# A change to a kernel

A Trainium2 kernel in Tile for eight cores. Each change is traced through the code before it is run; then its result is given, and at the end why.

## The inputs

From the reference program:

~~~python
kernel_name = 'mk_xattn_ffn_d1_seqx_r4_7a5432'
~~~

The reference program's inputs, by name, type and shape, before any split over the cores:

~~~text
x: bfloat16 [32, 112, 256]
ctx_768: bfloat16 [32, 375, 192]
L0_xattn_ln1_g: bfloat16 [256]
L0_xattn_ln1_b: bfloat16 [256]
L0_xattn_ln2_g: bfloat16 [192]
L0_xattn_ln2_b: bfloat16 [192]
L0_xattn_Wq: bfloat16 [256, 256]
L0_xattn_bq: bfloat16 [256]
L0_xattn_Wk: bfloat16 [192, 256]
L0_xattn_bk: bfloat16 [256]
L0_xattn_Wv: bfloat16 [192, 256]
L0_xattn_bv: bfloat16 [256]
L0_xattn_Wo: bfloat16 [256, 256]
L0_xattn_bo: bfloat16 [256]
L0_ffn_gate_w: bfloat16 [8, 256]
L0_ffn_lb_bias: bfloat16 [8]
L0_ffn_expert_gate_w: bfloat16 [8, 128, 256]
L0_ffn_expert_up_w: bfloat16 [8, 128, 256]
L0_ffn_expert_down_w: bfloat16 [8, 256, 128]
L0_ffn_shared_gate_w: bfloat16 [256, 256]
L0_ffn_shared_up_w: bfloat16 [256, 256]
L0_ffn_shared_down_w: bfloat16 [256, 256]
~~~

## The kernel

This version passes the check below. Parts that the changes do not touch are left out, as marked.

~~~python
from concourse import bass, mybir
from concourse.libnrt import PhysicalAddress, logical_to_physical_core_id
from concourse.kernels.custom_comms.operand import get_peer_info
from concourse.masks import make_identity
F32 = mybir.dt.float32
F32R = mybir.dt.float32r
BF = mybir.dt.bfloat16
FP16 = mybir.dt.float16
ALU = mybir.AluOpType
ACT = mybir.ActivationFunctionType
AX = mybir.AxisListType
PE, DVE, ACTE, POOL = (
    mybir.EngineType.PE, mybir.EngineType.DVE, mybir.EngineType.Activation, mybir.EngineType.Pool,
# ... lines 14 to 16 left out
NEG = -1.0e30
# ... lines 18 to 27 left out
class Bank:
    def __init__(self):
        self.t = None
    def f(self, p, n, lo=0):
        return self.t[:p, lo : lo + n]
# ... lines 33 to 46 stand in the diff
            if k in self.writer:
                deps.add(self.writer[k])
            elif not isinstance(k, Bank):
                raise KeyError(k)
        for k in w:
            if k in self.writer:
                deps.add(self.writer[k])
            deps.update(self.readers.get(k, ()))
        for k in r:
            self.readers.setdefault(k, []).append(i)
# ... lines 57 to 136 stand in the diff
    ) as pp, tc.tile_pool(name="dram", bufs=1, space=bass.MemoryType.DRAM) as dp, tc.manual_schedule(
        engines={PE, DVE, ACTE, POOL, mybir.EngineType.SP}
    ):
        def sb(shape, dt, name):
            return cp.tile(shape, dt, name=name)
# ... lines 142 to 149 stand in the diff
            op("ACT", cost, fn, r, w, **k)
        def pool(cost, fn, r, w, **k):
            op("POOL", cost, fn, r, w, **k)
        def sp(fn, r, w, **k):
            op("SP", 400, fn, r, w, **k)
        xs = sb([L, NB, D], BF, "xs")
        wq = sb([128, 2, 256], BF, "wq")
        wk = sb([96, 2, 256], BF, "wk")
        cx = sb([T, NB, 3, DK], BF, "cx")
        vg = sb([2, 128], BF, "vg")
        vr = sb([6, 128], BF, "vr")
        vr2 = sb([2, 96], BF, "vr2")
        g2b = sb([128, DK], BF, "g2b")
        wv = sb([96, 2, 256], BF, "wv")
        wo = sb([128, 2, 256], BF, "wo")
        bo = sb([1, 256], BF, "bo")
        ew = sb([128, 3, 256], BF, "ew")
        gw = sb([8, 256], BF, "gw")
        lb = sb([L, 8], BF, "lb")
        sw = sb([128, 3, 2, 256], BF, "sw")
        zb = sb([128, 512], BF, "zb")
        tiny = sb([1, 1], F32, "tiny")
        mhalf = sb([128, 4], F32, "mhalf")
        ones_b = sb([1, 128], BF, "ones_b")
        ones_f = sb([128, 128], F32, "ones_f")
        idb = sb([128, 128], BF, "idb")
# ... lines 176 to 190 left out
        cmv = sb([T, NB * 3, 2], F32, "cmv")
        crs = sb([T, NB * 3], F32, "crs")
        cT = sb([96, NB, 2, T, 3], BF, "cT")
# ... lines 194 to 196 left out
        cb = sb([8, DK], F32, "cb")
        cbs = sb([8, 1], F32, "cbs")
        cbh = sb([8, DK], BF, "cbh")
        cbw = sb([8, DK], BF, "cbw")
        xsh = sb([L, NB, 2, 2, 2], BF, "xsh")
        sdr = sb([8, NB * L], BF, "sdr")
        qkh = sb([96, 2, NB * L], BF, "qkh")
        qkl = sb([96, 2, NB * L], BF, "qkl")
        x1 = sb([L, NB, D], F32, "x1")
        x1mv = sb([L, NB, 2], F32, "x1mv")
        x1r = sb([L, NB], F32, "x1r")
        xfT = sb([128, 4, NB * L], FP16, "xfT")
        lg = sb([L, NB, 8], F32, "lg")
# ... lines 210 to 226 stand in the diff
        gwT = sb([128, 2, 8], BF, "gwT")
        swT = sb([128, 2, 768], BF, "swT")
        wall = sb([128, 8, 768], BF, "wall")
        xc = sb([L, NB, D], F32, "xc")
        ewT = sb([128, 768], BF, "ewT")
# ... lines 232 to 238 left out
        sall = sb([8, 16], F32, "sall")
# ... lines 240 to 244 left out
        bst = per([L, 6], F32, "bst")
        cst = [per([T, 6], F32, f"cst{t}_") for t in range(3)]
        Ss, mxs, Es, dens, rdens = (
            per([L, 375], F32, "S"), per([L, 1], F32, "mx"), per([L, 375], FP16, "E"), per([L, 1], F32, "den"),
            per([L, 1], F32, "rden"),
# ... lines 250 to 256 stand in the diff
        nc.sync.dma_start(out=wq[:], in_=ins[A + "Wq"].rearrange("(k p) e -> p k e", p=128))
        nc.scalar.dma_start(out=wk[:], in_=ins[A + "Wk"].rearrange("(k p) e -> p k e", p=96))
        nc.sync.dma_start(out=vg[:], in_=row("ln1_g", 128))
        nc.sync.dma_start(out=g2b[:], in_=ins[A + "ln2_g"].rearrange("(o d) -> o d", o=1).to_broadcast([128, DK]))
        nc.scalar.dma_start(out=xs[:], in_=ins["x"].rearrange("b p d -> p b d"))
        for b in range(NB):
            nc.sync.dma_start(out=cx[:, b], in_=ins["ctx_768"][b].rearrange("(p t) d -> p t d", t=3))
        nc.sync.dma_start(out=ew[:, 0], in_=ins[Fk + "expert_gate_w"][0])
        nc.sync.dma_start(out=ew[:, 1], in_=ins[Fk + "expert_up_w"][0])
        nc.sync.dma_start(
            out=ew[:, 2].rearrange("p (a i) -> p a i", a=2),
            in_=ins[Fk + "expert_down_w"][0].rearrange("(a p) i -> p a i", p=128),
        )
        nc.sync.dma_start(out=wv[:], in_=ins[A + "Wv"].rearrange("(k p) e -> p k e", p=96))
        nc.sync.dma_start(out=wo[:], in_=ins[A + "Wo"].rearrange("(k p) e -> p k e", p=128))
        nc.sync.dma_start(out=bo[:], in_=ins[A + "bo"].rearrange("(o d) -> o d", o=1))
        nc.sync.dma_start(out=gw[:], in_=ins[Fk + "gate_w"][:, :])
        nc.sync.dma_start(out=lb[:], in_=ins[Fk + "lb_bias"].rearrange("(o e) -> o e", o=1).to_broadcast([L, 8]))
        for i, n in enumerate(["shared_gate_w", "shared_up_w", "shared_down_w"]):
# ... lines 276 to 292 stand in the diff
        def hilo(dst, full, rk, wk_):
            dve(70, lambda: V.tensor_copy(dst[:, 0], full), [rk], [wk_ + "h"])
            dve(72, lambda: V.tensor_tensor(dst[:, 1], full, dst[:, 0], op=ALU.subtract), [rk, wk_ + "h"], [wk_ + "l"])
        def keep_warm(n, at=0):
            b = Bank()
# ... lines 298 to 304 stand in the diff
        dve(
            70,
            lambda: V.tensor_reduce(rmask[:], idb[:8, 4:8], axis=AX.X, op=ALU.add, negate=True), ["idb"], ["rmask"],
        )
        def tr_w(src, rows, key):
            b = Bank()
            def f():
                p = b.h(128, 4 * rows).rearrange("p (e r) -> p e r", e=2)
                for e in range(2):
                    for k in range(2):
                        P.transpose(
                            p[:, e, k * rows : (k + 1) * rows], src[:, k, e * 128 : (e + 1) * 128], idb[:rows, :rows]
                        )
            pe(4 * rows, f, [key, "idb"], [b])
            return b
        b1 = tr_w(wq, 128, "wq")
        dve(331, lambda: V.tensor_copy(wqT[:].rearrange("p e r -> p (e r)"), b1.h(128, 512)), [b1], ["wqT"])
        b2 = tr_w(wk, 96, "wk")
        dve(265, lambda: V.tensor_copy(wkT[:].rearrange("p e r -> p (e r)"), b2.h(128, 384)), [b2], ["wkT"])
        b3 = Bank()
        pe(128, lambda: P.transpose(b3.h(128, 2), vg[:], idb[:2, :2]), ["vg", "idb"], [b3])
        dve(67, lambda: V.tensor_copy(gT[:], b3.h(128, 2)), [b3], ["gT"])
        dve(67, lambda: V.tensor_copy(vb3[:, :, 0], b3.h(128, 2)), [b3], ["vb3g"])
        bm = Bank()
        def f():
            p = bm.f(128, 384).rearrange("p (k d) -> p k d", k=2)
            for k in range(2):
                for e in range(2):
                    P.matmul(
                        p[:, k], lhsT=wqT[:, e, k * 128 : (k + 1) * 128], rhs=wkT[:, e, :], start=(e == 0), stop=(e == 1)
                    )
        pe(768, f, ["wqT", "wkT"], [bm])
        bx = Bank()
        def f():
            p = bx.h(128, 896).rearrange("p (k n) -> p k n", k=2)
# ... lines 340 to 346 stand in the diff
        for b in range(NB):
            dve(75, lambda b=b: V.bn_aggr(xmv[:, b, :], bst[b][:]), [f"bst{b}"], [f"xmv{b}"])
        for k in range(2):
            dve(
                329,
                lambda k=k: V.scalar_tensor_tensor(
                    Ma[:, k], bm.f(128, DK, k * DK), gT[:, k : k + 1], g2b[:], op0=ALU.mult, op1=ALU.mult,
                    accum_out=mrs[:, k : k + 1],
                ),
                [bm, "gT", "g2b"], [f"Ma{k}"],
            )
        dve(70, lambda: V.tensor_scalar(mrs[:], mrs[:], -1.0 / DK, None, op0=ALU.mult), ["Ma0", "Ma1"], ["mrs"])
        for k in range(2):
            act(
                347, lambda k=k: S.activation(Mhl[:, 0, k], Ma[:, k], ACT.Identity, bias=mrs[:, k : k + 1]),
                [f"Ma{k}", "mrs"], [f"Mh{k}"],
            )
        for k in range(2):
            dve(
                329,
                lambda k=k: V.scalar_tensor_tensor(
                    Mhl[:, 1, k], Ma[:, k], mrs[:, k : k + 1], Mhl[:, 0, k], op0=ALU.add, op1=ALU.subtract
# ... lines 369 to 390 left out
        def f():
            for e in range(2):
                for k in range(2):
                    P.matmul(
                        bu.f(128, 2, 2 * e), lhsT=wq[:, k, e * 128 : (e + 1) * 128], rhs=vb3[:, k, 0:2],
                        start=(k == 0), stop=(k == 1),
                    )
# ... lines 398 to 408 left out
        def f():
            for n, (h, e) in enumerate(((0, 0), (1, 0), (0, 1), (1, 1))):
                P.matmul(
                    br.f(8, DK), lhsT=uhl[:, h, e].rearrange("p c u -> p (c u)"), rhs=wkT[:, e, :], start=(n == 0),
                    stop=(n == 3),
                )
# ... lines 415 to 425 left out
        dve(
            269,
            lambda: V.scalar_tensor_tensor(cbw[:], cbh[:], rmask[:], cb[:], op0=ALU.mult, op1=ALU.add),
            ["cbf", "cbh", "rmask"], ["cbw"],
        )
        bs = Bank()
        def f():
            for b in range(NB):
                P.matmul(
                    bs.f(8, L, b * L), lhsT=xsh[:, b].rearrange("p c h u -> p (c h u)"), rhs=idb[:L, :L], start=True,
                    stop=True,
                )
        pe(448, f, ["xshh", "xshl", "idb"], [bs])
        act(424, lambda: S.copy(sdr[:], bs.f(8, 448)), [bs, "tab0"], ["sdr"])
        for j in range(2):
            bq = Bank()
            def mm(h, j=j, bq=bq):
                for k in range(2):
                    P.matmul(
                        bq.f(96, 448), lhsT=Mhl[:, h, k, j * 96 : (j + 1) * 96], rhs=xT[:, k, :],
                        start=(h == 0 and k == 0), stop=False,
                    )
            def kk(j=j, bq=bq):
# ... lines 449 to 455 stand in the diff
                [bq, f"qkh{j}"], [f"qkl{j}"],
            )
        for b in range(NB):
            sl = slice(b * 3, b * 3 + 3)
            bc = Bank()
            def f(b=b, bc=bc):
                p = bc.h(96, 768).rearrange("p (j t k) -> p j t k", j=2, t=3)
# ... lines 463 to 514 stand in the diff
                lambda b=b: nc.sync.dma_start(
                    out=rb_[b][:], in_=rdr[b].rearrange("(o p) t -> o (p t)", o=1).to_broadcast([L, 375])
                ),
                [f"rdr{b}"], [f"rbc{b}"],
            )
        be = Bank()
        def f():
            p = be.h(128, 768)
            for m in range(3):
                for k in range(2):
                    o = m * 256 + k * 128
                    P.transpose(p[:, o : o + 128], ew[:, m, k * 128 : (k + 1) * 128], idb[:])
        pe(768, f, ["ew", "idb"], [be])
        act(691, lambda: S.copy(ewT[:], be.h(128, 768)), [be, "tab0"], ["ewT"])
        def share():
            with tc.collective(replica_groups=RG, shared_outs=[wall[:]], sems=1) as cc:
                (recv,) = cc.sems
                inc = cc.remote_dma_broadcast_einops(wall[:], ewT[:], remote_sem=recv, repeat="R p f -> S p R f")
                cc.wait_inc(recv, inc, acquire=[wall[:]])
        pool(100, share, ["ewT"], ["wall_"])
        op("X", 7500, None, ["wall_"], ["wall"])
        bt = tr_w(wv, 96, "wv")
        for e in range(2):
            dve(
                329,
                lambda e=e: V.scalar_tensor_tensor(
                    wg[:, e], bt.h(128, 384)[:, e * DK : (e + 1) * DK], 1.0, g2b[:], op0=ALU.mult, op1=ALU.mult,
                    accum_out=wgs[:, e : e + 1],
# ... lines 543 to 562 left out
        def f():
            for k in range(2):
                n = 0
                for h in range(2):
                    for e in range(2):
                        P.matmul(
                            bo_.f(96, 256, k * 256), lhsT=wgh[:, h, e, k * 96 : (k + 1) * 96], rhs=wo[:, e, :],
                            start=(n == 0), stop=(n == 3),
                        )
                        n += 1
# ... lines 573 to 575 left out
        def f():
            for e in range(2):
                for k in range(2):
                    P.matmul(
                        b6.f(128, 1, e), lhsT=wv[:, k, e * 128 : (e + 1) * 128], rhs=v2T[:, k : k + 1],
                        start=(k == 0), stop=(k == 1),
                    )
# ... lines 583 to 586 left out
        def f():
            p = b7.f(L, 256)
            for e in range(2):
                for h in range(2):
                    P.matmul(
                        p, lhsT=vhl[:, h, e : e + 1].to_broadcast([128, L]), rhs=wo[:, e, :],
                        start=(e == 0 and h == 0), stop=False,
                    )
            P.matmul(p, lhsT=ones_b[:, :L], rhs=bo[:], start=False, stop=True)
# ... lines 596 to 599 left out
                623, lambda b=b: G.tensor_tensor(xc[:, b], xs[:, b], cvo[:], op=ALU.add), ["xs", "cvo"], [f"xc{b}"]
            )
        b8 = Bank()
        def f():
            for k in range(2):
                P.transpose(b8.h(128, 16)[:, 8 * k : 8 * k + 8], gw[:, k * 128 : (k + 1) * 128], idb[:8, :8])
        pe(256, f, ["gw", "idb"], [b8])
        dve(73, lambda: V.tensor_copy(gwT[:].rearrange("p k e -> p (k e)"), b8.h(128, 16)), [b8], ["gwT"])
        for s in range(2):
            b9 = Bank()
            def f(s=s, b9=b9):
                p = b9.h(128, 768)
                for m in range(2):
                    for k in range(2):
                        o = m * 256 + k * 128
                        P.transpose(p[:, o : o + 128], sw[:, m, s, k * 128 : (k + 1) * 128], idb[:])
                for a in range(2):
                    o = 512 + a * 128
                    P.transpose(p[:, o : o + 128], sw[:, 2, a, s * 128 : (s + 1) * 128], idb[:])
            pe(768, f, ["sw", "idb"], [b9])
            act(691, lambda s=s, b9=b9: S.copy(swT[:, s], b9.h(128, 768)), [b9, "tab0"], [f"swT{s}"])
        for b in range(NB):
            q = slice(b * L, (b + 1) * L)
            c0 = Bank()
            def f(b=b, q=q, c0=c0, qs=(qkh, qkl)):
                n = 0
                for qq in qs:
                    for j in range(2):
                        P.matmul(
                            c0.f(L, 375), lhsT=qq[:, j, q], rhs=cT[:, b, j].rearrange("p k t -> p (k t)"),
# ... lines 630 to 636 stand in the diff
                    out=Ss[b][:], in0=c0.f(L, 375), in1=rb_[b][:], scale=xr16[:, b : b + 1], scalar=-3.0e38,
                    op0=ALU.mult, op1=ALU.max, accum_out=mxs[b][:],
                ),
                [c0, f"rbc{b}", "xr16"], [f"S{b}"],
            )
            dve(69, lambda b=b: V.tensor_scalar(mxs[b][:], mxs[b][:], -1.0, None, op0=ALU.mult), [f"S{b}"], [f"mx{b}"])
            act(
                592, lambda b=b: S.activation(Es[b][:].rearrange("l (t k) -> l k t", t=3), Ss[b][:].rearrange("l (k t) -> l k t", t=3), ACT.Exp, bias=mxs[b][:], accum_out=dens[b][:]),
                [f"S{b}", f"mx{b}"], [f"E{b}"],
            )
            dve(75, lambda b=b: V.reciprocal(rdens[b][:], dens[b][:]), [f"E{b}"], [f"rden{b}"])
            c1 = Bank()
            def f(b=b, c1=c1):
                p = c1.h(T, 336, FP16)
                for t in range(3):
                    P.transpose(p[:, t * L : (t + 1) * L], Es[b][:, t * T : (t + 1) * T], idh[:L, :L])
            pe(336, f, [f"E{b}", "idh"], [c1])
            dve(
                419,
                lambda b=b, c1=c1: V.tensor_tensor(
                    ETs[b][:], c1.h(T, 336, FP16).rearrange("p (t l) -> p t l", t=3),
                    crs[:, b * 3 : b * 3 + 3].unsqueeze(2).to_broadcast([T, 3, L]), op=ALU.mult,
                ),
                [c1, f"crs{b}"], [f"ET{b}"],
            )
            c2 = Bank()
            def f(b=b, c2=c2):
                for j in range(2):
                    for t in range(3):
                        P.matmul(
                            c2.f(96, L, j * L), lhsT=cx[:, b, t, j * 96 : (j + 1) * 96], rhs=ETs[b][:, t],
                            start=(t == 0), stop=(t == 2),
                        )
            pe(672, f, [f"ET{b}", f"cx{b}"], [c2])
            act(238, lambda b=b, c2=c2: S.copy(PTs[b][:].rearrange("p j l -> p (j l)"), c2.f(96, 224)), [c2], [f"PT{b}"])
            c3 = Bank()
# ... lines 673 to 679 stand in the diff
                    x1[:, b], c3.f(L, D), rdens[b][:], xc[:, b], op0=ALU.mult, op1=ALU.add
                ),
                [c3, f"rden{b}", f"xc{b}"], [f"x1{b}"],
            )
# ... lines 684 to 708 stand in the diff
                for h, t in enumerate((xfh, xfl)):
                    for k in range(2):
                        P.transpose(
                            c4.h(128, 448, FP16)[:, (2 * h + k) * L : (2 * h + k + 1) * L],
                            t[b][:, k * 128 : (k + 1) * 128], idh[:L, :L],
                        )
            pe(448, f, [f"xfh{b}", f"xfl{b}", "idh"], [c4])
            act(
                424,
                lambda q=q, c4=c4: S.copy(xfT[:, :, q], c4.h(128, 448, FP16).rearrange("p (k l) -> p k l", k=4)), [c4],
                [f"xfT{b}"],
            )
            if b % 2 == 0:
                c5 = Bank()
            def f(b=b, q=q, c5=c5):
                for k in range(4):
                    P.matmul(
                        c5.f(L, 8, 8 * (b % 2)), lhsT=xfT[:, k, q], rhs=gwT[:, k % 2], start=(k == 0), stop=(k == 3)
                    )
            pe(330, f, [f"xfT{b}", "gwT"], [c5])
            if b % 2 == 0:
                continue
            h = b // 2
            bs_ = slice(2 * h, 2 * h + 2)
            hq = slice(h * HW, (h + 1) * HW)
            dve(
                80,
                lambda c5=c5, bs_=bs_: V.tensor_tensor(
                    lg[:, bs_], c5.f(L, 16).rearrange("p (b e) -> p b e", b=2),
                    lb[:].unsqueeze(1).to_broadcast([L, 2, 8]), op=ALU.add,
                ),
                [c5, "lb"], [f"lg{h}"],
            )
            def f(h=h):
                for i in range(2):
                    V.max(m8[:, 2 * h + i], lg[:, 2 * h + i])
            dve(154, f, [f"lg{h}"], [f"m8{h}"])
            dve(
                80,
                lambda bs_=bs_: V.tensor_tensor(
                    ws[:, bs_, 1], lg[:, bs_], m8[:, bs_, 1:2].to_broadcast([L, 2, 8]), op=ALU.is_ge
# ... lines 750 to 771 stand in the diff
            w2 = wd[:, 2 * h : 2 * h + 2]
            wsh = ws[:, 2 * h : 2 * h + 2]
            act(120, lambda h=h, g=g: S.activation(g, lg[:, 2 * h : 2 * h + 2], ACT.Tanh, scale=0.5), [f"lg{h}", "tab1"], [f"th{h}"])
            dve(75, lambda g=g: V.tensor_scalar(g, g, 0.5, 0.5, op0=ALU.mult, op1=ALU.add), [f"th{h}"], [f"sg_{h}"])
            dve(80, lambda g=g, wsh=wsh: V.tensor_tensor(g, g, wsh[:, :, 1], op=ALU.mult), [f"sg_{h}", f"sel{h}"], [f"sg{h}"])
            dve(80, lambda g=g, w2=w2: V.tensor_reduce(w2, g, axis=AX.X, op=ALU.add), [f"sg{h}"], [f"wd_{h}"])
            dve(75, lambda w2=w2: V.tensor_scalar(w2, w2, 1e-8, None, op0=ALU.add), [f"wd_{h}"], [f"we{h}"])
            dve(75, lambda w2=w2: V.reciprocal(w2, w2), [f"we{h}"], [f"wd{h}"])
            dve(
                80,
                lambda g=g, w2=w2, wsh=wsh: V.tensor_tensor(
                    wsh[:, :, 0], g, w2.unsqueeze(2).to_broadcast([L, 2, 8]), op=ALU.mult
                ),
                [f"sg{h}", f"wd{h}"], [f"ws{h}"],
            )
        d0 = Bank()
        def f():
            for b in range(NB):
                P.matmul(
                    d0.f(1, 16), lhsT=ones_f[:L, 0:1], rhs=ws[:, b].rearrange("p a e -> p (a e)"), start=(b == 0),
                    stop=(b == NB - 1),
                )
        pe(500, f, ["ws0", "ws1"], [d0])
        dve(81, lambda: V.tensor_copy(st[:], d0.f(1, 16)), [d0], ["st"])
        def share2():
            with tc.collective(replica_groups=RG, shared_outs=[sall[:]], sems=1, stream="st") as cc:
                (recv,) = cc.sems
# ... lines 799 to 805 stand in the diff
        dve(119, lambda: V.reciprocal(wm[:, 8:16], wm[:, 8:16]), ["wm1"], ["wm2"])
        dve(77, lambda: V.tensor_tensor(wm[:, 0:8], d1.f(128, 16)[:, 0:8], wm[:, 8:16], op=ALU.mult), [d1, "wm2"], ["wm"])
        for m in range(8):
            if m < 5:
                act(
                    400,
                    lambda m=m: S.activation(wds[:, m], wall[:, m, 512:768], ACT.Copy, scale=wm[:, m : m + 1]),
                    ["wm", "wall"], [f"wds{m}"],
                )
            else:
                dve(
                    196,
                    lambda m=m: V.tensor_scalar(wds[:, m], wall[:, m, 512:768], wm[:, m : m + 1], None, op0=ALU.mult),
                    ["wm", "wall"], [f"wds{m}"],
                )
        order = (8, 9, 0, 1, 2, 3, 4, 5, 6, 7)
        i = 0
        for h in range(2):
            for e in order:
                q = slice(h * HW, (h + 1) * HW)
                hb = (2 * h, 2 * h + 1)
                w = wall[:, e] if e < 8 else swT[:, e - 8]
                wkey = "wall" if e < 8 else f"swT{e - 8}"
# ... lines 829 to 858 stand in the diff
            def f(es, first, last, b=b, d3=d3):
                q = slice(b * L, (b + 1) * L)
                for n, e in enumerate(es):
                    r = wds[:, e] if e < 8 else swT[:, e - 8, 512:768]
                    P.matmul(
                        d3.f(L, D), lhsT=hT[:, e, q], rhs=r, start=(first and n == 0),
                        stop=(last and n == len(es) - 1),
                    )
            es = order
            pe(
                256 * len(es), lambda f=f, es=es: f(es, True, True),
# ... lines 870 to 877 stand in the diff
                r = arm.logical % 8
                base = arm.logical - r
                pa0 = _phys(base)
                if r != 0:
# ... lines 882 to 894 left out
~~~

## The check

Each version is built for the chip and then run in the instruction-level simulator with its race detector on. The run must end, and the outputs must be finite and agree with the reference within bounds. A version can fail by a data race, a semaphore race, a deadlock, NaN or inf, wrong values, a read of memory that it has not written, or a refusal by the build. The simulator fills memory that was never written with NaN and refuses most reads of bytes that still belong to an earlier tile. Tile gives a tile its slot at its first write; tiles of one tag take their slots in the order in which the code first writes them, while other ready work may be reordered; a deadlock over slots is found when the kernel is built.

## Change 1, to the kernel above

~~~diff
--- before.py
+++ after.py
@@ -33,14 +33,12 @@
     def h(self, p, n, dt=BF):
         return self.t[:p, 0 : (n + 1) // 2].bitcast(dt)[:, 0:n]
 class Sched:
-    LAT = {"PE": 200, "DVE": 130, "ACT": 130, "POOL": 130, "SP": 1900, "X": 0}
-    SAME = {"PE": 0, "DVE": 125, "ACT": 60, "POOL": 60, "SP": 1900, "X": 0}
     def __init__(self, banks, start):
         self.ops, self.banks, self.start = [], banks, start
         self.writer, self.readers = {}, {}
     def have(self, key, t):
         self.op("X", 0, None, w=[key], at=t)
-    def op(self, eng, cost, fn, r=(), w=(), at=0, prio=0):
+    def op(self, eng, cost, fn, r=(), w=(), at=0, prio=0, rows=128):
         i = len(self.ops)
         deps = set()
         for k in r:
@@ -57,80 +55,55 @@
         for k in w:
             self.writer[k], self.readers[k] = i, []
         deps.discard(i)
-        self.ops.append(dict(eng=eng, cost=cost, fn=fn, deps=deps, bk={k for k in (*r, *w) if isinstance(k, Bank)},
-                             at=at, prio=prio, name=str([x for x in w if isinstance(x, str)][:1])))
+        self.ops.append(dict(eng=eng, cost=cost, fn=fn, deps=deps, bk=[k for k in (*r, *w) if isinstance(k, Bank)],
+                             at=at, prio=prio, rows=rows, name=str([x for x in w if isinstance(x, str)][:1])))
         return i
-    def run(self):
-        ops, n = self.ops, len(self.ops)
-        succ = [[] for _ in ops]
-        for i, o in enumerate(ops):
-            for d in o["deps"]:
-                succ[d].append(i)
-        lat = lambda d, i: (self.SAME if ops[d]["eng"] == ops[i]["eng"] else self.LAT)[ops[d]["eng"]]
-        rank = [0.0] * n
-        for i in reversed(range(n)):
-            rank[i] = ops[i]["cost"] + max([lat(i, s) + rank[s] for s in succ[i]], default=0) + ops[i]["prio"]
-        users = {}
-        for i, o in enumerate(ops):
+    def run(self, plan, bank_seq, filler):
+        seq = iter(bank_seq)
+        done = set()
+        for i in plan:
+            if i < 0:
+                filler(-i)
+                continue
+            o = self.ops[i]
+            assert o["deps"] <= done
+            done.add(i)
             for b in o["bk"]:
-                users.setdefault(b, []).append(i)
-        left = {b: len(u) for b, u in users.items()}
-        free_at = {t: 0.0 for t in range(len(self.banks))}
-        bank_of, busy_until = {}, {}
-        eng_free, fin, done = {}, {}, set()
-        npred = [len(o["deps"]) for o in ops]
-        ready = [i for i in range(n) if npred[i] == 0]
-        order = []
-        while ready:
-            best = None
-            avail = sorted(free_at.values())
-            for i in ready:
-                o = ops[i]
-                t = max([o["at"], self.start] + [fin[d] + lat(d, i) for d in o["deps"]])
-                new = [b for b in o["bk"] if b not in bank_of]
-                if new:
-                    if len(avail) < len(new):
-                        continue
-                    t = max(t, avail[len(new) - 1])
-                if o["eng"] != "X":
-                    t = max(t, eng_free.get(o["eng"], 0))
-                key = (t, -rank[i])
-                if best is None or key < best[0]:
-                    best = (key, i, t, new)
-            assert best is not None, "no PSUM bank"
-            (_, i, t, new) = best
-            ready.remove(i)
-            o = ops[i]
-            for b in new:
-                c = min((x for x in free_at), key=lambda x: (free_at[x] > t, -free_at[x] if free_at[x] <= t else free_at[x]))
-                bank_of[b] = c
-                b.t = self.banks[c]
-                del free_at[c]
-            fin[i] = t + o["cost"]
-            if o["eng"] != "X":
-                eng_free[o["eng"]] = fin[i]
-            for b in o["bk"]:
-                left[b] -= 1
-                busy_until[b] = max(busy_until.get(b, 0), fin[i] + self.LAT[o["eng"]])
-                if left[b] == 0:
-                    free_at[bank_of[b]] = busy_until[b]
-            o["t"] = t
-            order.append(i)
+                if b.t is None:
+                    b.t = self.banks[next(seq)]
             if o["fn"] is not None:
                 o["fn"]()
-            for s in succ[i]:
-                npred[s] -= 1
-                if npred[s] == 0:
-                    ready.append(s)
-        assert len(order) == n
-        return max(fin.values())
+        assert len(done) == len(self.ops)
+PLAN = [
+    21, 0, 24, 23, 22, 1, 2, 25, 3, 27, 4, 20, 26, 6, 29, 28, 31, 30, -2, 32, 5, 38, 35, 7, 83, 86, 39, 37, 18, 57,
+    8, 33, 95, 84, 19, 131, 9, 59, 101, 96, 92, 105, 34, 10, 114, 110, 132, 94, 36, 111, 11, -2, 119, 97, 12, 123,
+    43, 102, 98, 14, 13, -1, 135, 44, 15, 42, 87, -3, 145, 120, 45, 16, 40, 41, 99, 58, 50, 52, -4, 60, 103, 46, 51,
+    61, 104, 47, 62, 106, 93, -5, 78, 63, 17, 48, 107, 147, 64, 53, 49, 65, 54, 148, 56, 100, 121, 55, 73, 85, 122,
+    108, 66, 74, 88, 67, 113, 71, 89, 68, 79, 72, 125, 149, 69, 112, 90, 70, 150, 115, 109, -4, 80, 124, 116, 75,
+    136, 81, 126, 137, 146, 138, 76, 82, -3, 139, 117, 127, 77, 129, 91, 140, 128, -3, 171, 143, 130, 200, 141, 172,
+    118, 142, 151, 173, 201, 174, 144, 133, 202, 152, 203, 175, 153, 204, 176, 154, 205, 220, 177, 134, 206, 178,
+    155, 221, 156, 207, 179, 157, 180, 208, 222, 223, 158, 246, 224, 181, 225, 209, 182, 226, 159, 183, 227, 185,
+    184, 160, 210, 228, 186, 211, 187, 229, 161, 212, 162, 213, 188, 214, 230, 189, 163, 215, 231, 164, 165, 232,
+    216, 166, 233, 234, -14, 217, 167, 235, 218, -3, 168, 236, 169, -1, 219, 237, 170, 238, 190, 277, 191, 192, 247,
+    239, 307, 278, 248, 193, 240, 249, 194, 254, 280, 250, 241, 308, 255, 242, 195, 251, 256, 300, 281, 252, 196,
+    257, 297, 282, 197, 301, 258, 253, 259, 314, 243, 260, 298, 279, 261, 302, 315, 290, 262, 316, 263, 293, 299,
+    264, 291, 309, 286, 294, 198, 292, 311, 295, 287, 244, 288, 283, 312, 245, 304, 313, 284, 335, 285, 305, 306,
+    332, 199, 336, 337, 265, 338, 333, 266, 267, 334, 317, 310, 339, 268, 289, 270, 329, 274, 303, 269, 275, 326,
+    296, 271, 276, 340, 272, 320, 327, 273, 323, 328, 321, 345, 330, 322, 324, 331, 318, 325, 319, 341, 346, 347,
+    349, 342, 343, 353, 350, 351, 348, 354, 355, 344, 352, 356,
+]
+BANKS = [
+    0, 1, 0, 2, 0, 2, 1, 3, 4, 5, 6, 2, 4, 3, 2, 0, 1, 1, 4, 6, 5, 6, 4, 0, 5, 0, 1, 5, 1, 0, 2, 1, 0, 5, 1, 5, 0,
+    2, 0, 5, 2, 5, 5, 2, 5, 0, 2, 1, 2, 5, 0, 3, 4, 5, 0, 6, 0, 5, 2, 6, 0, 5, 2, 0, 5, 6, 2, 5, 0, 4, 6, 0, 6, 0,
+    6,
+]
 def kernel(tc, ins, outs):
     nc = tc.nc
     A = "L0_xattn_"
     Fk = "L0_ffn_"
     out = outs[0]
     NB, L, D, LK, DK, T = 4, 112, 256, 375, 192, 125
-    CP = 0.513
+    HW = 2 * L
     V, S, G, P = nc.vector, nc.scalar, nc.gpsimd, nc.tensor
     with tc.tile_pool(name="const", bufs=1) as cp, tc.tile_pool(
         name="ps", bufs=1, space=bass.MemoryType.PSUM
@@ -142,8 +115,8 @@
         banks = [pp.tile([128, 512], F32, name=f"bank{i}", tag=f"bank{i}") for i in range(8)]
         sd = Sched(banks, 9200)
         op, have = sd.op, sd.have
-        def pe(cols, fn, r, w, **k):
-            op("PE", cols * CP, fn, r, w, **k)
+        def pe(cols, fn, r, w, rows=128, **k):
+            op("PE", cols, fn, r, w, rows=rows, **k)
         def dve(cost, fn, r, w, **k):
             op("DVE", cost, fn, r, w, **k)
         def act(cost, fn, r, w, **k):
@@ -210,17 +183,14 @@
         m8 = sb([L, NB, 8], F32, "m8")
         ws = sb([L, NB, 2, 8], F32, "ws")
         ngm = sb([L, NB, 8], BF, "ngm")
-        mT = sb([8, NB * L], BF, "mT")
-        mb = sb([128, 2, 8, 2 * L], BF, "mb")
-        mdr = dp.tile([2, 8, 2 * L], BF, name="mdr")
+        mT = sb([8, HW], BF, "mT")
+        mP = sb([128, HW], BF, "mP")
+        mb = sb([128, 8, 2 * L], BF, "mb")
+        mdr = dp.tile([8, 2 * L], BF, name="mdr")
         rdr = dp.tile([NB, T, 3], F32, name="rdr")
         wg = sb([128, 2, DK], F32, "wg")
         wgs = sb([128, 2], F32, "wgs")
         wgh = sb([128, 2, 2, DK], BF, "wgh")
-        css = sb([T, 12], F32, "css")
-        csm = sb([T, 12], F32, "csm")
-        csq = sb([T, 12], F32, "csq")
-        junk = sb([T, 192], BF, "junk")
         rmask = sb([8, 1], F32, "rmask")
         hT = sb([128, 10, NB * L], BF, "hT")
         wvo = sb([96, 2, 256], F32, "wvo")
@@ -250,7 +220,6 @@
         )
         ETs, PTs, xst = per([T, 3, L], FP16, "ET"), per([96, 2, L], F32, "PT"), per([L, 6], F32, "xst")
         xfs, xfh, xfl = per([L, D], F32, "xf"), per([L, D], FP16, "xfh"), per([L, D], FP16, "xfl")
-        HW = 2 * L
         sls = [sb([128, HW], BF, f"sl{i}") for i in range(20)]
         def row(n, p):
             return ins[A + n].rearrange("(k p) -> k p", p=p)
@@ -276,17 +245,18 @@
             nc.sync.dma_start(out=sw[:, i], in_=ins[Fk + n].rearrange("(a p) h -> p a h", p=128))
         make_identity(nc, idb[:])
         for i, n in enumerate(["ln1_b", "bq", "bv"]):
-            nc.gpsimd.dma_start(out=vr[2 * i : 2 * i + 2, :], in_=row(n, 128))
-        nc.gpsimd.dma_start(out=vr2[:], in_=row("ln2_b", 96))
+            nc.scalar.dma_start(out=vr[2 * i : 2 * i + 2, :], in_=row(n, 128))
+        nc.scalar.dma_start(out=vr2[:], in_=row("ln2_b", 96))
         nc.vector.memset(zb[:], 0.0)
         nc.vector.memset(tiny[:], 0.0)
         nc.scalar.activation(tiny[:], tiny[:], ACT.Exp)
         nc.vector.memset(mhalf[:], -0.5)
         nc.vector.memset(ones_b[:], 1.0)
         nc.vector.memset(ones_f[:], 1.0)
+        nc.gpsimd.memset(mP[:], 0.0)
         for k, t in dict(
-            idb=10300, wq=11070, wk=11450, vg=11500, xs=12500, g2b=11800, cx0=13000, cx1=13700, cx2=14100, cx3=14550,
-            ew=15400, wv=15700, wo=16100, bo=16100, gw=16400, lb=16900, sw=18400, vr=14600, vr2=15100,
+            idb=10300, mP0=11000, wq=11070, wk=11450, vg=11500, xs=12500, g2b=11800, cx0=13000, cx1=13700, cx2=14100, cx3=14550,
+            ew=15400, wv=15700, wo=16100, bo=16100, gw=16400, lb=16900, sw=18400, vr=13600, vr2=14000,
         ).items():
             have(k, t)
         op("ACT", 0, None, w=["tab0"], at=11620)
@@ -298,7 +268,10 @@
             def f():
                 for _ in range(n):
                     P.matmul(b.f(128, 512), lhsT=zb[:, 0:128], rhs=zb[:], start=True, stop=True)
-            op("PE", n * 427, f, [], [b], at=at, prio=1e6)
+            op("PE", n * 512, f, [], [b], at=at, prio=1e6)
+        def filler(n):
+            for _ in range(n):
+                P.matmul(banks[7][:, 0:512], lhsT=zb[:, 0:128], rhs=zb[:], start=True, stop=True)
         keep_warm(4)
         dve(135, lambda: V.tensor_copy(idf[:], idb[:]), ["idb"], ["idf"])
         dve(102, lambda: V.tensor_copy(idh[:], idb[:]), ["idb"], ["idh"])
@@ -340,7 +313,7 @@
             for k in range(2):
                 for b in range(NB):
                     P.transpose(p[:, k, b * L : (b + 1) * L], xs[:, b, k * 128 : (k + 1) * 128], idb[:L, :L])
-        pe(896, f, ["xs", "idb"], [bx])
+        pe(896, f, ["xs", "idb"], [bx], rows=112)
         act(798, lambda: S.copy(xT[:].rearrange("p k n -> p (k n)"), bx.h(128, 896)), [bx, "tab0"], ["xT"])
         for b in range(NB):
             dve(335, lambda b=b: V.bn_stats(bst[b][:], xs[:, b]), ["xs"], [f"bst{b}"])
@@ -449,7 +422,7 @@
                 P.matmul(bq.f(96, 448), lhsT=cbw[:, j * 96 : (j + 1) * 96], rhs=sdr[:], start=False, stop=True)
             pe(896, lambda mm=mm: mm(0), ["Mh0", "Mh1", "xT"], [bq])
             pe(896, lambda mm=mm: mm(1), ["Ml0", "Ml1", "xT"], [bq])
-            pe(448, kk, ["cbw", "sdr"], [bq])
+            pe(448, kk, ["cbw", "sdr"], [bq], rows=8)
             act(424, lambda j=j, bq=bq: S.copy(qkh[:, j], bq.f(96, 448)), [bq], [f"qkh{j}"])
             dve(
                 535, lambda j=j, bq=bq: V.tensor_tensor(qkl[:, j], bq.f(96, 448), qkh[:, j], op=ALU.subtract),
@@ -463,52 +436,21 @@
                 for j in range(2):
                     for t in range(3):
                         P.transpose(p[:, j, t, :T], cx[:, b, t, j * 96 : (j + 1) * 96], idb[:T, :T])
-            pe(750, f, [f"cx{b}", "idb"], [bc])
+            pe(750, f, [f"cx{b}", "idb"], [bc], rows=125)
             act(
                 676,
                 lambda b=b, bc=bc: S.copy(cT[:, b].rearrange("p j k t -> p j t k"), bc.h(96, 768).rearrange("p (j t k) -> p j t k", j=2, t=3)[:, :, :, :T]),
                 [bc, "tab0"], [f"cT{b}"],
             )
-            if b < 4:
+            for t in range(3):
+                dve(269, lambda b=b, t=t: V.bn_stats(cst[t][b][:], cx[:, b, t]), [f"cx{b}"], [f"cst{b}{t}"])
+            def f(b=b):
                 for t in range(3):
-                    dve(269, lambda b=b, t=t: V.bn_stats(cst[t][b][:], cx[:, b, t]), [f"cx{b}"], [f"cst{b}{t}"])
-                def f(b=b):
-                    for t in range(3):
-                        V.bn_aggr(cmv[:, b * 3 + t, :], cst[t][b][:])
-                dve(225, f, [f"cst{b}{t}" for t in range(3)], [f"cmv{b}"])
-                dve(
-                    70, lambda sl=sl: V.tensor_scalar(crs[:, sl], cmv[:, sl, 1], 1e-5, None, op0=ALU.add), [f"cmv{b}"],
-                    [f"crs_{b}"],
-                )
-            else:
-                for t in range(3):
-                    i = b * 3 + t
-                    act(
-                        450,
-                        lambda b=b, t=t, i=i: S.activation(
-                            junk[:], cx[:, b, t], ACT.Square, scale=float(DK) ** -0.5, accum_out=css[:, i : i + 1]
-                        ),
-                        [f"cx{b}", "tab0"], [f"css{b}{t}", "junk"],
-                    )
-                pool(
-                    1500, lambda b=b, sl=sl: G.tensor_reduce(csm[:, sl], cx[:, b], axis=AX.X, op=ALU.add), [f"cx{b}"],
-                    [f"csm{b}"],
-                )
-                dve(72, lambda sl=sl: V.tensor_tensor(csq[:, sl], csm[:, sl], csm[:, sl], op=ALU.mult), [f"csm{b}"], [f"csq{b}"])
-                dve(
-                    70, lambda sl=sl: V.tensor_scalar(crs[:, sl], css[:, sl], 1e-5, None, op0=ALU.add),
-                    [f"css{b}{t}" for t in range(3)], [f"crse{b}"],
-                )
-                dve(
-                    72,
-                    lambda sl=sl: V.scalar_tensor_tensor(
-                        crs[:, sl], csq[:, sl], -1.0 / (DK * DK), crs[:, sl], op0=ALU.mult, op1=ALU.add
-                    ),
-                    [f"csq{b}", f"crse{b}"], [f"crs_{b}"],
-                )
+                    V.bn_aggr(cmv[:, b * 3 + t, :], cst[t][b][:])
+            dve(225, f, [f"cst{b}{t}" for t in range(3)], [f"cmv{b}"])
             pool(
-                824, lambda sl=sl: G.tensor_tensor(crs[:, sl], crs[:, sl], mhalf[:T, :3], op=ALU.pow), [f"crs_{b}"],
-                [f"crs{b}"],
+                890, lambda sl=sl: G.tensor_scalar(crs[:, sl], cmv[:, sl, 1], 1e-5, -0.5, op0=ALU.add, op1=ALU.pow),
+                [f"cmv{b}"], [f"crs{b}"],
             )
             sp(lambda b=b, sl=sl: nc.sync.dma_start(out=rdr[b], in_=crs[:, sl]), [f"crs{b}"], [f"rdr{b}"])
             sp(
@@ -630,7 +572,7 @@
                             start=(n == 0), stop=(n == 3),
                         )
                         n += 1
-            pe(1500, f, ["qkh0", "qkh1", "qkl0", "qkl1", f"cT{b}"], [c0])
+            pe(1500, f, ["qkh0", "qkh1", "qkl0", "qkl1", f"cT{b}"], [c0], rows=96)
             dve(
                 530,
                 lambda b=b, c0=c0: V.tensor_tensor_reduce(
@@ -673,7 +615,7 @@
             def f(b=b, c3=c3):
                 for j in range(2):
                     P.matmul(c3.f(L, D), lhsT=PTs[b][:, j], rhs=wvo[:, j], start=(j == 0), stop=(j == 1))
-            pe(2048, f, [f"PT{b}", "wvo"], [c3])
+            pe(2048, f, [f"PT{b}", "wvo"], [c3], rows=96)
             dve(
                 396,
                 lambda b=b, c3=c3: V.scalar_tensor_tensor(
@@ -684,25 +626,28 @@
             dve(335, lambda b=b: V.bn_stats(xst[b][:], x1[:, b]), [f"x1{b}"], [f"xst{b}"])
             dve(75, lambda b=b: V.bn_aggr(x1mv[:, b, :], xst[b][:]), [f"xst{b}"], [f"x1mv{b}"])
             rr = slice(b, b + 1)
-            dve(
-                69, lambda b=b, rr=rr: V.tensor_scalar(x1r[:, rr], x1mv[:, b, 1:2], 1e-5, None, op0=ALU.add),
-                [f"x1mv{b}"], [f"x1r_{b}"],
-            )
             pool(
-                505, lambda rr=rr: G.tensor_tensor(x1r[:, rr], x1r[:, rr], mhalf[:L, 0:1], op=ALU.pow),
-                [f"x1r_{b}"], [f"x1r{b}"],
+                570,
+                lambda b=b, rr=rr: G.tensor_scalar(
+                    x1r[:, rr], x1mv[:, b, 1:2], 1e-5, -0.5, op0=ALU.add, op1=ALU.pow
+                ),
+                [f"x1mv{b}"], [f"x1r{b}"],
             )
             dve(
                 323,
-                lambda b=b, rr=rr: V.tensor_scalar(
-                    xfs[b][:], x1[:, b], x1mv[:, b, 0:1], x1r[:, rr], op0=ALU.subtract, op1=ALU.mult
-                ),
-                [f"x1{b}", f"x1mv{b}", f"x1r{b}"], [f"xf{b}"],
-            )
-            act(300, lambda b=b: S.copy(xfh[b][:], xfs[b][:]), [f"xf{b}"], [f"xfh{b}"])
-            dve(
-                323, lambda b=b: V.tensor_tensor(xfl[b][:], xfs[b][:], xfh[b][:], op=ALU.subtract),
-                [f"xf{b}", f"xfh{b}"], [f"xfl{b}"],
+                lambda b=b: V.tensor_scalar(xfs[b][:], x1[:, b], x1mv[:, b, 0:1], None, op0=ALU.subtract),
+                [f"x1{b}", f"x1mv{b}"], [f"xf{b}"],
+            )
+            act(
+                310, lambda b=b, rr=rr: S.activation(xfh[b][:], xfs[b][:], ACT.Copy, scale=x1r[:, rr]),
+                [f"xf{b}", f"x1r{b}"], [f"xfh{b}"],
+            )
+            dve(
+                396,
+                lambda b=b, rr=rr: V.scalar_tensor_tensor(
+                    xfl[b][:], xfs[b][:], x1r[:, rr], xfh[b][:], op0=ALU.mult, op1=ALU.subtract
+                ),
+                [f"xf{b}", f"xfh{b}", f"x1r{b}"], [f"xfl{b}"],
             )
             c4 = Bank()
             def f(b=b, c4=c4):
@@ -750,22 +695,32 @@
                 ),
                 [f"lg{h}", f"m8{h}"], [f"sel{h}"],
             )
-            dve(73, lambda bs_=bs_: V.tensor_copy(ngm[:, bs_], ws[:, bs_, 1]), [f"sel{h}"], [f"ngm{h}"])
+            if h == 0:
+                dve(73, lambda bs_=bs_: V.tensor_copy(ngm[:, bs_], ws[:, bs_, 1]), [f"sel{h}"], [f"ngm{h}"])
+            else:
+                dve(
+                    73,
+                    lambda bs_=bs_: V.tensor_scalar(ngm[:, bs_], ws[:, bs_, 1], -1.0, 1e30, op0=ALU.add, op1=ALU.mult),
+                    [f"sel{h}"], [f"ngm{h}"],
+                )
             c6 = Bank()
             def f(h=h, c6=c6):
                 for i in range(2):
                     P.transpose(c6.h(8, HW)[:, i * L : (i + 1) * L], ngm[:, 2 * h + i], idb[:L, :L])
             pe(224, f, [f"ngm{h}", "idb"], [c6])
-            dve(160, lambda hq=hq, c6=c6: V.tensor_copy(mT[:, hq], c6.h(8, HW)), [c6], [f"mT{h}"])
-            sp(lambda h=h, hq=hq: nc.sync.dma_start(out=mdr[h], in_=mT[:, hq]), [f"mT{h}"], [f"mdr{h}"])
+            if h == 1:
+                dve(181, lambda c6=c6: V.tensor_copy(mP[:8], c6.h(8, HW)), [c6, "mP0"], ["mP"])
+                continue
+            dve(181, lambda c6=c6: V.tensor_copy(mT[:], c6.h(8, HW)), [c6], ["mT"])
+            sp(lambda: nc.sync.dma_start(out=mdr[:], in_=mT[:]), ["mT"], ["mdr"])
             sp(
-                lambda h=h: nc.sync.dma_start(
-                    out=mb[:, h].rearrange("p e l -> p (e l)"),
-                    in_=mdr[h].rearrange("(o e) l -> o (e l)", o=1).to_broadcast([128, 8 * HW]),
-                ),
-                [f"mdr{h}"], [f"mb_{h}"],
-            )
-            op("X", 1400, None, [f"mb_{h}"], [f"mb{h}"])
+                lambda: nc.sync.dma_start(
+                    out=mb[:].rearrange("p e l -> p (e l)"),
+                    in_=mdr[:].rearrange("(o e) l -> o (e l)", o=1).to_broadcast([128, 8 * HW]),
+                ),
+                ["mdr"], ["mb_"],
+            )
+            op("X", 1400, None, ["mb_"], ["mb"])
         act(1300, lambda: S.activation(tiny[:], tiny[:], ACT.Silu), [f"E{b}" for b in range(NB)], ["tab1"])
         for h in range(2):
             g = sg[:, 2 * h : 2 * h + 2]
@@ -799,7 +754,7 @@
                 inc = cc.remote_dma_broadcast_einops(sall[:], st[:], remote_sem=recv, repeat="R p f -> S (R p) f")
                 cc.wait_inc(recv, inc, acquire=[sall[:]])
         pool(100, share2, ["st"], ["sall_"])
-        op("X", 2200, None, ["sall_"], ["sall"])
+        op("X", 3000, None, ["sall_"], ["sall"])
         d1 = Bank()
         pe(256, lambda: P.matmul(d1.f(128, 16), lhsT=ones_f[:8, :], rhs=sall[:], start=True, stop=True), ["sall"], [d1])
         dve(73, lambda: V.tensor_scalar(wm[:, 8:16], d1.f(128, 16)[:, 8:16], 1.0, None, op0=ALU.max), [d1], ["wm1"])
@@ -829,30 +784,33 @@
                 d2 = Bank()
                 sl = sls[i]
                 i += 1
-                def f(e=e, q=q, w=w, d2=d2):
-                    for g in range(2):
+                msk = h == 1 and e < 8
+                def f(e=e, q=q, w=w, d2=d2, msk=msk):
+                    for g in (1, 0):
                         for k in range(2):
                             o = g * 256 + k * 128
                             P.matmul(
                                 d2.f(128, HW, g * HW), lhsT=w[:, o : o + 128], rhs=xfT[:, k, q], start=(k == 0),
-                                stop=(k == 1),
+                                stop=(k == 1 and not (msk and g == 0)),
                             )
-                pe(4 * HW, f, [wkey, *(f"xfT{b}" for b in hb)], [d2])
+                    if msk:
+                        P.matmul(d2.f(128, HW), lhsT=idb[:, e : e + 1].to_broadcast([128, 128]), rhs=mP[:], start=False, stop=True)
+                pe((5 if msk else 4) * HW, f, [wkey, *(f"xfT{b}" for b in hb), *(["mP", "idb"] if msk else [])], [d2])
                 act(238, lambda sl=sl, d2=d2: S.activation(sl[:], d2.f(128, HW), ACT.Silu), [d2, "tab1"], [f"sl{h}{e}"])
+                done = h == 1 or e >= 8
                 dve(
                     302,
                     lambda e=e, q=q, sl=sl, d2=d2: V.tensor_tensor(hT[:, e, q], sl[:], d2.f(128, HW, HW), op=ALU.mult),
-                    [f"sl{h}{e}", d2], [f"hT{h}{e}" if e >= 8 else f"hU{h}{e}"],
+                    [f"sl{h}{e}", d2], [f"hT{h}{e}" if done else f"hU{h}{e}"],
                 )
-                if e < 8 and e % 2:
-                    eng, cost = ("DVE", 300) if h else ("POOL", 1100)
-                    en = V if h else G
+                if not done and e % 2:
+                    eng, cost, en = ("DVE", 300, V) if e in (1, 5) else ("POOL", 1100, G)
                     op(
                         eng, cost,
-                        lambda e=e, h=h, q=q, en=en: en.tensor_tensor(
-                            hT[:, e - 1 : e + 1, q], hT[:, e - 1 : e + 1, q], mb[:, h, e - 1 : e + 1], op=ALU.mult
+                        lambda e=e, q=q, en=en: en.tensor_tensor(
+                            hT[:, e - 1 : e + 1, q], hT[:, e - 1 : e + 1, q], mb[:, e - 1 : e + 1], op=ALU.mult
                         ),
-                        [f"hU{h}{e - 1}", f"hU{h}{e}", f"mb{h}"], [f"hT{h}{e - 1}", f"hT{h}{e}"],
+                        [f"hU{h}{e - 1}", f"hU{h}{e}", "mb"], [f"hT{h}{e - 1}", f"hT{h}{e}"],
                     )
         for b in range(NB):
             d3 = Bank()
@@ -870,8 +828,9 @@
                 [*(f"hT{b // 2}{e}" for e in es), *(f"wds{e}" for e in es if e < 8)], [d3],
             )
             dve(335, lambda b=b, d3=d3: V.tensor_tensor(y[b][:], d3.f(L, D), x1[:, b], op=ALU.add), [d3, f"x1{b}"], [f"y{b}"])
-            op("X", 3000, None, [f"y{b}"], [f"o{b}"], prio=1250 * (3 - b))
-        sd.run()
+            op("X", 3400, None, [f"y{b}"], [f"a{b}"])
+            op("OUT", 1274, None, [f"a{b}"], [f"o{b}"])
+        sd.run(PLAN, BANKS, filler)
         orr = out.rearrange("(r b) p d -> b p r d", r=8)
         with tc.collective(replica_groups=RG, shared_outs=[t[:] for t in rb], sems=NB, stream="out") as cc:
             for arm in tc.SwitchCoreId([mybir.EngineType.Pool, mybir.EngineType.SP], n=128):
~~~

### Trace

1. The hunks, in order.
- `Sched.run` loses its list scheduler. It now walks `PLAN`, asserts dependencies, draws banks from `BANKS`, and calls `filler` for negative entries.
- `CP` goes and `HW` moves up.
- `mT` shrinks to one half, `mP` [128,224] is new, `mb`/`mdr` hold one half, and `css`/`csm`/`csq`/`junk` go.
- The `vr`/`vr2` loads move to the scalar queue. `mP` gets a gpsimd memset under key `mP0`.
- `filler` writes `banks[7]`.
- `crs` and `x1r` become a GpSimd `tensor_scalar` (add, pow).
- `xf` is no longer scaled; `xfh`/`xfl` apply the scale.
- The h=1 mask becomes -1e30, added by a matmul into the gate columns of `d2`; h=0 keeps the multiply.
- The output ops gain an `"OUT"` placeholder.

2. Does `PLAN` match the operation numbering? The `have` keys take 0..19 (idb 0, mP0 1, wq 2 … vr 18, vr2 19), tab0 20, warm-up 21, idf/idh/rmask 22–24, `b1` 25. From the end: four output ops for each of four rows give 341..356. The `d2` section has 34 ops for h=0 and 30 for h=1, so it begins at 277. The batch section has 20+29+20+26=95 ops, so it spans 151..245, with tab1 at 246 and the gate ops at 247..260. This fits the plan: 154, 174, 203 and 223 (the four Exps) precede 246, and the last entry is 356.

3. Can `assert o["deps"] <= done` fire? Trips tried:
- First: `21, 0, 24` puts idb before rmask; `2, 25` and `3, 27` put the weights before the transposes; `26 … 28 … 32` puts both copies before `bm`.
- Middle: context block b0 is 83..91. 86, 87 and 85 precede aggr 88, then 89, 90, 91. For b1, 95, 96 and 94 precede 97.
- Last: 341, 342, 343, 344 appear in that order, and 345 follows `323, 328, 321` without needing h=1.
- 345 is b=1, so it needs the h=0 `hT` ops 279, 282, 289, 296, 303 and 310 and the eight `wds` ops 269..276. All stand earlier. 341 needs the same set.
- 349 and 353 need h=1 products ending at 319, 322, 325, 328, 331, 334, 337, 340, 313, 316. All precede 349.
No breach appears.

4. Does `BANKS` suffice? It has 37+37+1=75 entries. The printed Bank objects number 73: 6 up to `bx`, 17 through `b9`, 20 for `c0..c4`, 4 for `c5`/`c6`, 26 for `d0`, `d1`, `d2` and `d3`. Some lines are left out, so two further ones there would make 75. Aligning the sequence from the end tests that below.

5. Can a bank be handed out while its former holder still has a reader later in the plan? Nothing in `run` forbids this any more, so it must be traced. The last 28 allocations are: 277→1, 307→2, 280→5, 195→0, 300→3, 297→4, 314→5, 261→0, 290→6, 293→0, 286→5, 311→2, 244→6, 283→0, 304→5, 335→2, 332→0, 265→5, 338→6, 317→2, 329→5, 326→0, 320→4, 323→6, 345→0, 341→6, 349→0, 353→6.
- 307 is last read by 309, before 311. 280 by 282, before 314. 314 by 316, before 286.
- 261 by 262, before 293; 290 by 292, before 244; 244 (`c6`) by 245, before 338.
- 265 (`d1`) is read by 266 and 268, both before 329. 338 by 340, before 323; 323 by 325, before 341.
- 345 by 346, before 349; 341 by 342, before 353.
Just earlier, 170 (`c5`, bank 2) is read by 191 before 307, and 219 (bank 5) by 240 before 280. At the start, `b2` (bank 0) is read by 28 before `bm` 32; `b3` (bank 2) by 31 and 30 before 83. Every trip tried is clean, and the alignment confirms the count. Allocations between those ends were not all run; the same exact fit is expected. Since each bank is one tile, Tile orders the accesses by their emitted order.

6. Does `filler` disturb anything? It writes bank 7, which `BANKS` never contains, from `zb`, which a memset fills. A filler between two groups clears only bank 7's bits, since the Trainium skill's PSUM page limits a `first_mm` clear to the bank written. No one reads it.

7. Does the mask matmul accumulate properly? Columns 0..223 are the gate and 224..447 the up half, in one bank. With `for g in (1, 0)`, g=1 starts, adds and ends. Then g=0, k=0 with start clears the bank's bits but not the data, so up stays intact. k=1 adds, and the mask with `start=False` adds on columns just written. Had g=0 gone first, the g=1 start would have cleared the gate bits and the mask would overwrite; the reversed loop closes that.

8. Are the mask's values right? `(ws-1)*1e30` gives 0 for a chosen expert and -1e30 otherwise, representable in bf16. `lhsT=idb[:, e:e+1]` broadcast picks row e of `mP`. Rows 8..127 come from the memset, rows 0..7 from the copy keyed on `mP0`, so no NaN enters. Silu at -1e30 tends to zero, and the product with a finite up half is zero, matching a multiplicative mask. The sum -1e30 plus the gate stays finite. The printed lines do not show how the simulator forms Silu; x times sigmoid gives -0.

9. Is the h=0 path whole? `mT` → `mdr` → `mb` is written once, h=1 leaves by `continue`, and X op 199 precedes 289, 296, 303 and 310. For e=1 and 5 DVE multiplies; for 3 and 7 POOL does, on SBUF operands only. Keys `hU0{e}` feed them; for h=1 `done` yields `hT1{e}` directly, which `d3` names.

10. Are the new norms equivalent? `crs` = (var+1e-5)^-0.5 as before, written straight from `cmv` in SBUF. `xfh`=fp16((x−mean)·r), and `xfl`=(x−mean)·r−xfh; the pair still sums to the old value. `x1r` precedes both by key, and the per-partition scale pointer is the form `wds` also uses.

11. The scalar-queue loads: a cast would need GpSimd, per the skill's DMA page. `vg` and `bo`, bf16 vectors of the same family, load over sync, so the sources are evidently bf16.

12. Removed code takes no wait by hand; orders come from Tile. The `"OUT"` engine is never looked up. Weighing: the riskiest access is bank reuse under a fixed list, closed by the releases in step 5, next the mask matmul, closed by the g order. The forecast is a pass, with residual doubt on untraced middle banks and Silu at -1e30.

Verdict before the run: it passes the check (chance of passing: 88 in 100).

### Result

The version was refused by the build.

~~~text
AssertionError: tensor_scalar on nc.gpsimd: op0=add and op1=pow must each be one of bypass, add, subtract, mult, max, min, is_equal, is_gt, is_ge, is_le, is_lt, the Pool engine's TENSOR_SCALAR op set (neuron-cc: NCC_IXCG966 "Instruction engine check failed (Pool)"; a bit-vector op pair is a Vector-engine-only form there, NCC_IBIR766). not_equal and the bit-vector ops run on nc.vector.tensor_scalar; divide, pow, mod and abs_max on neither engine's tensor_scalar
~~~

## Trying a fix

The message refuses a `tensor_scalar` on `nc.gpsimd` whose pair is `op0=add` and `op1=pow`: `pow` is outside the Pool op set, and the Vector engine's `tensor_scalar` has no `pow` either. Change 1 folded the DVE add and the Pool `tensor_tensor` power into one such call for `crs`, and did the same for `x1r`. Step 10 of the trace compared only the arithmetic. The call for `crs` is emitted first, at plan entry 89, so the `x1r` call carries the same slip unseen. A repair can supply the power as `G.tensor_tensor` with `mhalf`, the form the passing kernel used. `PLAN` holds literal operation numbers, so adding an operation would shift later ones; both instructions must stay inside one `pool` operation. Issuing the add on `G` too keeps the add off DVE.

~~~diff
--- before.py
+++ after.py
@@ -450,5 +450,9 @@
             dve(225, f, [f"cst{b}{t}" for t in range(3)], [f"cmv{b}"])
             pool(
-                890, lambda sl=sl: G.tensor_scalar(crs[:, sl], cmv[:, sl, 1], 1e-5, -0.5, op0=ALU.add, op1=ALU.pow),
+                890,
+                lambda sl=sl: (
+                    G.tensor_scalar(crs[:, sl], cmv[:, sl, 1], 1e-5, None, op0=ALU.add),
+                    G.tensor_tensor(crs[:, sl], crs[:, sl], mhalf[:T, :3], op=ALU.pow),
+                ),
                 [f"cmv{b}"], [f"crs{b}"],
             )
@@ -629,6 +633,7 @@
             pool(
                 570,
-                lambda b=b, rr=rr: G.tensor_scalar(
-                    x1r[:, rr], x1mv[:, b, 1:2], 1e-5, -0.5, op0=ALU.add, op1=ALU.pow
+                lambda b=b, rr=rr: (
+                    G.tensor_scalar(x1r[:, rr], x1mv[:, b, 1:2], 1e-5, None, op0=ALU.add),
+                    G.tensor_tensor(x1r[:, rr], x1r[:, rr], mhalf[:L, 0:1], op=ALU.pow),
                 ),
                 [f"x1mv{b}"], [f"x1r{b}"],
~~~

A lone `add` is in the listed Pool set, and the in-place `tensor_tensor` power passed before. Tile orders the second instruction after the first through `crs` or `x1r`, and every operand starts at partition 0, so each core reads its own partitions. Operation numbers, keys and the 75 bank entries do not move. The refusal came early in the plan, so a later fault could still show: bank reuse in the middle, or Silu at -1e30. That risk is moderate. Chance of passing: 82 in 100.

The patched version passed the check.

The pass confirms that the split form builds and that later accesses and values hold in the simulator; the patched version was not run on a chip. It removes the fault and gives up only the fused calls of the two norms. The two hunks were not tested apart.

Three statements of the try need correcting. "Step 10 of the trace compared only the arithmetic": it also looked at the SBUF source, the key order and the scale pointer, but not at the operator set. "emitted first, at plan entry 89": operation 98, the second context block's, comes first. "both instructions must stay inside one": renumbering `PLAN` would serve too.

## Why change 1 failed

The rule, from the build's message, is that the Pool engine's `tensor_scalar` takes both of its operators from a fixed set that has no power. `tensor_tensor` is a separate instruction, and this kernel's passing form shows that it takes the power on that engine. Before the change, the add ran on the Vector engine and the power ran as that second form against the constant tile, so no illegal pair was ever built.

On a chip. The build refuses this version, so no program exists and nothing reaches a chip.

The trace in hindsight. Step 10 went wrong. It accepted the fused `crs` call on its value and its SBUF source, "`crs` = (var+1e-5)^-0.5 as before", and never asked whether GpSimd's `tensor_scalar` accepts `pow`. Step 1 had listed the new operator pair, and no later step checked its legality.

The clue was printed. The removed lines kept the two steps apart, with the power on `G.tensor_tensor` and a constant tile `mhalf` filled with -0.5, a detour that suggests the scalar form was not available. That is a hint, not proof.

Step 5 inferred the middle of the bank list, which is printed but was not traced, from an exact fit at both ends. The patched version keeps `PLAN` and `BANKS` unchanged and passes, so the bank order, the mask's -1e30 through Silu and the loads on the scalar queue hold in the check. Steps 2 and 4 counted correctly: the ids end at 356 and `BANKS` has 75 entries.

To carry over. When a change fuses two elementwise steps into one GpSimd `tensor_scalar`, check each of `op0` and `op1` against that engine's op set for that instruction; an op that is accepted in `tensor_tensor` need not be accepted in `tensor_scalar`.
